# Per-batch bias semaphores and a new SBUF overlay for the layer-0 weights and activations in the raw Bass two-layer conditional MLP kernel

A Trainium2 kernel in raw Bass, reviewed for correctness before it was run.

## The reference

~~~python
import numpy as np
import jax
import jax.numpy as jnp
def _softmax(x, axis=-1):
    return jax.nn.softmax(x, axis=axis)
def _gelu(x):
    return jax.nn.gelu(x, approximate=True)
def _silu(x):
    return jax.nn.silu(x)
def _sigmoid(x):
    return jax.nn.sigmoid(x)
def _layernorm(x, axis=-1, eps=1e-05):
    m = jnp.mean(x, axis=axis, keepdims=True)
    v = jnp.var(x, axis=axis, keepdims=True)
    return (x - m) / jnp.sqrt(v + eps)
def _scatter_add(tgt, idx, src, axis=0):
    return tgt.at[idx].add(src)
def _segment_sum(src, seg, n):
    return jax.ops.segment_sum(src, seg, n)
kernel_name = 'mk_cond_resid_d2_seqx_r4_7130ee'
def setup_inputs(seed: int=0):
    np.random.seed(seed)
    _w = jnp.asarray
    def _rec_inputs():
        import jax
        import jax.numpy as jnp
        _rk = jax.random.key(seed)
        x = -0.0003929 + 0.9999 * jax.random.normal(jax.random.fold_in(_rk, 1), (2, 1024, 256), jnp.float32)
        _lenS = 1024 - jax.random.randint(jax.random.fold_in(_rk, 7), (2,), 0, max(1, 1024 // 4) + 1, jnp.int32)
        _lenS2 = 1024 - jax.random.randint(jax.random.fold_in(_rk, 8), (2,), 0, max(1, 1024 // 4) + 1, jnp.int32)
        itok_B_0_63 = jax.random.randint(jax.random.fold_in(_rk, 11), (2,), 0, 64, jnp.int32)
        itok_B_0_2 = jax.random.randint(jax.random.fold_in(_rk, 12), (2,), 0, 3, jnp.int32)
        return (x, itok_B_0_63, itok_B_0_2)
    x, itok_B_0_63, itok_B_0_2 = _rec_inputs()
    def _L0_cond_setup():
        import jax, jax.numpy as jnp
        import numpy as np
        NUM_CATEGORIES = 64
        INPUT_DIM = 256
        HIDDEN_DIM = 256
        B = 64
        S = 64
        key = jax.random.key(seed)
        kx, kc, kw = jax.random.split(key, 3)
        x = jax.random.normal(kx, (B, S, INPUT_DIM), dtype=jnp.float32)
        cat_ids = jax.random.randint(kc, (B,), 0, NUM_CATEGORIES, dtype=jnp.int32)
        W = 0.02 * jax.random.normal(kw, (NUM_CATEGORIES, INPUT_DIM, HIDDEN_DIM), dtype=jnp.float32)
        b = jnp.zeros((NUM_CATEGORIES, HIDDEN_DIM), dtype=jnp.float32)
        return {'x': x, 'cat_ids': cat_ids, 'W': W, 'b': b}
    _L0_cond_all = _L0_cond_setup()
    _L0_cond_in = {k: v for k, v in _L0_cond_all.items() if k in ('W', 'b')}
    del _L0_cond_all
    def _L1_cond_setup():
        import jax, jax.numpy as jnp
        import numpy as np
        B, S, D, F, E = (8, 512, 256, 1024, 5)
        def _dense(x, wi_, wo_):
            return jax.nn.relu(x @ wi_) @ wo_
        key = jax.random.key(seed)
        ks = jax.random.split(key, 9)
        sc = 0.02
        return {'hidden_states': jax.random.normal(ks[0], (B, S, D), jnp.float32), 'type_label': jax.random.randint(ks[1], (B,), 0, E, jnp.int32), 'wi': jax.random.normal(ks[2], (E, D, F), jnp.float32) * sc, 'wo': jax.random.normal(ks[3], (E, F, D), jnp.float32) * sc, 'swi': jax.random.normal(ks[4], (2, D, F), jnp.float32) * sc, 'swo': jax.random.normal(ks[5], (2, F, D), jnp.float32) * sc, 'g1': jax.random.normal(ks[6], (3 * D, D), jnp.float32) * sc, 'g2': jax.random.normal(ks[7], (D, 3), jnp.float32) * sc}
    _L1_cond_all = _L1_cond_setup()
    _L1_cond_in = {k: v for k, v in _L1_cond_all.items() if k in ('wi', 'wo', 'swi', 'swo', 'g1', 'g2')}
    del _L1_cond_all
    return {'x': x, 'itok_B_0_63': itok_B_0_63, 'itok_B_0_2': itok_B_0_2, 'L0_cond_W': _L0_cond_in['W'], 'L0_cond_b': _L0_cond_in['b'], 'L1_cond_wi': _L1_cond_in['wi'], 'L1_cond_wo': _L1_cond_in['wo'], 'L1_cond_swi': _L1_cond_in['swi'], 'L1_cond_swo': _L1_cond_in['swo'], 'L1_cond_g1': _L1_cond_in['g1'], 'L1_cond_g2': _L1_cond_in['g2']}
def reference(x, itok_B_0_63, itok_B_0_2, L0_cond_W, L0_cond_b, L1_cond_wi, L1_cond_wo, L1_cond_swi, L1_cond_swo, L1_cond_g1, L1_cond_g2):
    import jax
    import jax.numpy as jnp
    def _L0_cond_ref(x, cat_ids, W, b):
        import jax, jax.numpy as jnp
        import numpy as np
        NUM_CATEGORIES = 64
        INPUT_DIM = 256
        HIDDEN_DIM = 256
        B = 64
        S = 64
        selected_W = W[cat_ids]
        selected_b = b[cat_ids]
        out = jnp.einsum('bsd,bdh->bsh', x, selected_W) + selected_b[:, None, :]
        return out
    def _L1_cond_ref(hidden_states, type_label, wi, wo, swi, swo, g1, g2):
        import jax, jax.numpy as jnp
        import numpy as np
        B, S, D, F, E = (8, 512, 256, 1024, 5)
        def _dense(x, wi_, wo_):
            return jax.nn.relu(x @ wi_) @ wo_
        x = hidden_states
        s0 = _dense(x, swi[0], swo[0])
        s1 = _dense(x, swi[1], swo[1])
        wi_sel = wi[type_label]
        wo_sel = wo[type_label]
        h = jax.nn.relu(jnp.einsum('bsd,bdf->bsf', x, wi_sel))
        eo = jnp.einsum('bsf,bfd->bsd', h, wo_sel)
        gate_in = jnp.concatenate([eo[:, 0], s0[:, 0], s1[:, 0]], axis=-1)
        w = jax.nn.softmax(jax.nn.relu(gate_in @ g1) @ g2, axis=-1)
        w = w[:, :, None, None]
        return eo * w[:, 0] + s0 * w[:, 1] + s1 * w[:, 2]
    x = x + _L0_cond_ref(x, itok_B_0_63, L0_cond_W, L0_cond_b)
    x = x + _L1_cond_ref(x, itok_B_0_2, L1_cond_wi, L1_cond_wo, L1_cond_swi, L1_cond_swo, L1_cond_g1, L1_cond_g2)
    return x
_drawn_inputs = setup_inputs
def setup_inputs(seed=0):
    import zlib
    import numpy as np
    out = dict(_drawn_inputs(seed))
    spreads = {'L0_cond_b': (0.0, 0.1)}
    factors = {'L1_cond_g1': 67.871, 'L1_cond_g2': 8.0, 'L1_cond_swi': 2.811}
    for name, (base, spread) in spreads.items():
        noise = np.random.default_rng([zlib.crc32(name.encode()), seed]).standard_normal(out[name].shape)
        drawn = base * np.exp(spread * noise) if base else spread * noise
        out[name] = jnp.asarray(drawn.astype(out[name].dtype))
    for name, factor in factors.items():
        out[name] = (out[name] * factor).astype(out[name].dtype)
    return out
~~~

## The kernel before

This version failed with a semaphore race:

~~~text
SemaphoreRace: SP (I-140) increments semaphore 112:bias_loaded from 16 to 32 and is not ordered after DVE (I-1262)'s wait for it >= 16, which can be met by SP (I-77) (incremented it to 16) and also by this update: on hardware the wait may pass after either.
~~~

~~~python
from contextlib import ExitStack
import concourse.bass as bass
from concourse import mybir
P = 128
F32 = mybir.dt.float32
F32R = mybir.dt.float32r
I32 = mybir.dt.int32
ALU = mybir.AluOpType
ACT = mybir.ActivationFunctionType
AX = mybir.AxisListType
TOK = 512
DC = 2
SHARED = 2
GROUPS = 4
DIRECT = 2
WARMUP = 16
SLOTS = 3
RAW_A21, RAW_S = 896, 1024
RAW = RAW_S + 4 * P
WO, A11, A12, A22, S1, S2, S3, S4 = 0, 512, 640, 768, 896, 1024, 1152, 1280
A21 = S1
SPLIT = S4 + P
PLAIN = A22 + P
PAIRS = [((0, 0), (0, 1)), ((1, 1), (1, 0)), ((0, 0), (1, 0)), ((1, 1), (0, 1))]
PASSES = [(0, 0), (0, 1), (1, 2), (2, 2), (1, 3), (2, 3)]
KEPT = 4
N = len(PASSES) * GROUPS
PAD = 40
PARTS = [(0, 0, 0), (0, 0, 1), (0, 1, 1), (1, 1, 0), (1, 1, 1), (1, 0, 1)]
ORDER = [0, 2, 1, 3]
NTH = [1, 3, 2, 4]
def build(nc, x_t, cat_w, cat_b, mlp_w, mlp_ids, cat_ids, g1, g2, out_t):
    B, _, _, S = x_t.shape
    D = DC * P
    HALVES = S // TOK
    CATS = cat_w.shape[0]
    BANKS = mlp_w.shape[0]
    EXPERTS = BANKS - SHARED
    assert B == 2 and HALVES == 2
    with ExitStack() as ctx:
        def sb(name, shape, dt=F32, within=ctx):
            return within.enter_context(nc.sbuf_tensor(name, shape, dt))
        def psum(name):
            return ctx.enter_context(nc.psum_tensor(name, [P, TOK], F32))
        def sem(name):
            return ctx.enter_context(nc.semaphore(name))
        x1 = sb("x1", [P, B, HALVES, DC, TOK])
        part_hi = sb("part_hi", [P, len(PARTS), TOK], F32R)
        part_lo = sb("part_lo", [P, len(PARTS), TOK], F32R)
        t_raw = sb("t_raw", [P, 4, TOK])
        t_hi = sb("t_hi", [P, 2, 4, TOK], F32R)
        t_lo = sb("t_lo", [P, 2, 4, TOK], F32R)
        staged = sb("staged", [P, 2, RAW])
        m_hi = sb("m_hi", [P, SLOTS, SPLIT], F32R)
        m_lo = sb("m_lo", [P, SLOTS, SPLIT], F32R)
        kept = sb("kept", [P, 3, TOK])
        g1_sb = sb("g1_sb", [P, 3 * DC, D])
        g2_sb = sb("g2_sb", [P, DC, 3])
        bias = sb("bias", [P, B, DC])
        ones = sb("ones", [P, P])
        gate_part = sb("gate_part", [P, B, D])
        gate_h = sb("gate_h", [P, B * DC])
        logit_half = sb("logit_half", [P, B, 3])
        logit_part = sb("logit_part", [P, B, 3])
        neg_max = sb("neg_max", [P, B])
        exps = sb("exps", [P, B, 3])
        exp_sum = sb("exp_sum", [P, B])
        inv_sum = sb("inv_sum", [P, B])
        mix = sb("mix", [P, B, 3])
        table = sb("table", [P, 1])
        sb("fill", [P, PAD])
        with ExitStack() as early:
            x_hi = sb("x_hi", [P, B, HALVES, DC, TOK], F32R, early)
            x_lo = sb("x_lo", [P, B, HALVES, DC, TOK], F32R, early)
            w_raw = sb("w_raw", [P, B, DC * D], F32, early)
            w_hi = sb("w_hi", [P, B, DC * D], F32R, early)
            w_lo = sb("w_lo", [P, B, DC * D], F32R, early)
        y = sb("y", [P, KEPT, 2, DC * TOK])
        h_hi = sb("h_hi", [P, 2, 4, TOK], F32R)
        h_lo = sb("h_lo", [P, 2, 4, TOK], F32R)
        acc = [[psum(f"acc{s}{d}") for d in range(DC)] for s in range(2)]
        chain = psum("chain")
        left = psum("left")
        right = psum("right")
        corner = psum("corner")
        hidden = [left, chain, corner, right]
        x_loaded = [[[sem(f"x_loaded{b}{t}{d}") for d in range(DC)] for t in range(HALVES)] for b in range(B)]
        w_loaded = [[sem(f"w_loaded{b}{d}") for d in range(DC)] for b in range(B)]
        bias_loaded = sem("bias_loaded")
        staged_loaded = [sem(f"staged_loaded{i}") for i in range(2)]
        wo_loaded = [sem(f"wo_loaded{i}") for i in range(DIRECT)]
        g_loaded = sem("g_loaded")
        ones_ready = sem("ones_ready")
        x_hi_ready = [sem(f"x_hi_ready{b}") for b in range(B)]
        x_first_hi = sem("x_first_hi")
        x_split = [[sem(f"x_split{b}{t}") for t in range(HALVES)] for b in range(B)]
        w_hi_ready = sem("w_hi_ready")
        w_split = [sem(f"w_split{b}") for b in range(B)]
        layer0_done = sem("layer0_done")
        x1_ready = sem("x1_ready")
        part_hi_ready = sem("part_hi_ready")
        part_split = sem("part_split")
        b12_hi_ready = sem("b12_hi_ready")
        b12_split = sem("b12_split")
        t_ready = sem("t_ready")
        t_hi_ready = sem("t_hi_ready")
        t_split = sem("t_split")
        sums_ready = sem("sums_ready")
        m_hi_ready = sem("m_hi_ready")
        m_split = sem("m_split")
        direct_done = sem("direct_done")
        chain_done = sem("chain_done")
        left_done = sem("left_done")
        right_done = sem("right_done")
        kept_ready = sem("kept_ready")
        hidden_ready = sem("hidden_ready")
        h_hi_ready = sem("h_hi_ready")
        h_split = sem("h_split")
        outputs_done = sem("outputs_done")
        y_first = sem("y_first")
        y_second = sem("y_second")
        gate_sums = sem("gate_sums")
        gate_hidden_done = sem("gate_hidden_done")
        gate_steps = sem("gate_steps")
        logits_done = sem("logits_done")
        neg_max_ready = sem("neg_max_ready")
        exps_ready = sem("exps_ready")
        inv_ready = sem("inv_ready")
        mix_ready = sem("mix_ready")
        added = [[sem(f"added{b}{t}") for t in range(HALVES)] for b in range(B)]
        last_added = sem("last_added")
        out_written = sem("out_written")
        def x1_part(b, t, d):
            return x1[:, b, t, d, :]
        def x1_tile(b, t):
            return x1[:, b, t, :, :].rearrange("p d n -> p (d n)")
        def x_part(tensor, b, t, d):
            return tensor[:, b, t, d, :]
        def y_part(q, side, d):
            return y[:, q, side, d * TOK:(d + 1) * TOK]
        def part_no(tile, d):
            return PARTS.index((*tile, d))
        def load_x(eng, b, t):
            for d in range(DC):
                eng.dma_start(x1_part(b, t, d), x_t[b][:, d, t * TOK:(t + 1) * TOK]).then_inc(x_loaded[b][t][d], 16)
        def group_weights(bank, j, columns):
            return mlp_w[bank, j % GROUPS:j % GROUPS + 1, :, columns].rearrange("a k p n -> p (a k n)")
        def load_group(eng, bank, j):
            if j < DIRECT:
                eng.dma_start(staged[:, j % 2, A11:RAW_S], group_weights(bank, j, slice(A11, RAW_S))).then_inc(staged_loaded[j % 2], 16)
                eng.dma_start(staged[:, j % 2, WO:A11], group_weights(bank, j, slice(WO, A11))).then_inc(wo_loaded[j], 16)
            else:
                eng.dma_start(staged[:, j % 2, 0:RAW_S], group_weights(bank, j, slice(0, RAW_S))).then_inc(staged_loaded[j % 2], 16)
        def nth(j, i):
            return i + 1 if j < DIRECT else NTH[i]
        def first_part(j):
            return j + 1 if j < DIRECT else 2 * j + 1
        def second_part(j):
            return DIRECT + j + 1 if j < DIRECT else 2 * j + 2
        def before(j, each):
            return (j - DIRECT) * each
        def tile_used(j, i):
            return 8 * j + DC * (i + 1)
        def acc_done(q, side, d):
            return 8 * (q * GROUPS + GROUPS - 1) + 4 * side + DC + d + 1
        block = ctx.enter_context(nc.Block())
        @block.sync
        def _(sp):
            def load_layer0(b):
                cat = sp.value_load(cat_ids[0:1, b:b + 1], min_val=0, max_val=CATS - 1)
                for d in range(DC):
                    sp.dma_start(w_raw[:, b, d * D:(d + 1) * D], cat_w[bass.ds(cat, 1), :, d].rearrange("a p n -> p (a n)")
                                 ).then_inc(w_loaded[b][d], 16)
                sp.dma_start(bias[:, b, :], cat_b[bass.ds(cat, 1)].rearrange("a p d -> p (a d)")).then_inc(bias_loaded, 16)
            load_layer0(0)
            for q, (kind, _) in enumerate(PASSES):
                if kind == 0:
                    mlp = sp.value_load(mlp_ids[0:1, q:q + 1], min_val=0, max_val=EXPERTS - 1)
                    bank = bass.ds(mlp, 1)
                else:
                    bank = slice(EXPERTS + kind - 1, EXPERTS + kind)
                for j in range(q * GROUPS, (q + 1) * GROUPS):
                    if j >= 2:
                        sp.wait_ge(m_split, second_part(j - 2))
                    load_group(sp, bank, j)
                    if j == 1:
                        for t in range(HALVES):
                            load_x(sp, 1, t)
                        load_layer0(1)
                if q == 0:
                    sp.dma_start(g1_sb[:], g1).then_inc(g_loaded, 16)
                    sp.dma_start(g2_sb[:], g2).then_inc(g_loaded, 16)
            for b in range(B):
                sp.wait_ge(added[b][0], 3)
                sp.dma_start(out_t[b, :, :, 0:TOK], x1[:, b, 0, :, :]).then_inc(out_written, 16)
            for n, (b, t) in enumerate(PAIRS[PASSES[-1][1]]):
                for d in range(DC):
                    sp.wait_ge(last_added, n * DC + d + 1)
                    sp.dma_start(out_t[b, :, d, t * TOK:(t + 1) * TOK], x1_part(b, t, d)).then_inc(out_written, 16)
            sp.wait_ge(out_written, 16 * (B + 2 * DC))
        @block.gpsimd
        def _(pool):
            def subtract(out, a, b):
                return nc.gpsimd.tensor_tensor(out, a, b, ALU.subtract)
            def split_first(j, second):
                at, to = (WO, A11) if second else (A11, RAW_S)
                pool.wait_ge(m_hi_ready, second_part(j) if second else first_part(j))
                subtract(m_lo[:, j % SLOTS, at:to], staged[:, j % 2, at:to], m_hi[:, j % SLOTS, at:to].bitcast(F32)).then_inc(m_split, 1)
            def split_group(j):
                raw = staged[:, j % 2, :]
                pool.wait_ge(staged_loaded[j % 2], 16 * (j // 2 + 1))
                a11, a12, a22, a21 = (raw[:, at:at + P] for at in (A11, A12, A22, RAW_A21))
                s1, s2, s3, s4 = (raw[:, RAW_S + i * P:RAW_S + (i + 1) * P] for i in range(4))
                n = before(j, 4)
                nc.gpsimd.tensor_tensor(s1, a21, a22, ALU.add).then_inc(sums_ready, 1)
                subtract(s3, a11, a21).then_inc(sums_ready, 1)
                pool.wait_ge(sums_ready, n + 1)
                subtract(s2, s1, a11).then_inc(sums_ready, 1)
                pool.wait_ge(sums_ready, n + 3)
                subtract(s4, a12, s2).then_inc(sums_ready, 1)
                pool.wait_ge(m_hi_ready, first_part(j))
                subtract(m_lo[:, j % SLOTS, 0:PLAIN], raw[:, 0:PLAIN], m_hi[:, j % SLOTS, 0:PLAIN].bitcast(F32)).then_inc(m_split, 1)
                pool.wait_ge(m_hi_ready, second_part(j))
                subtract(m_lo[:, j % SLOTS, S1:SPLIT], raw[:, RAW_S:RAW], m_hi[:, j % SLOTS, S1:SPLIT].bitcast(F32)).then_inc(m_split, 1)
            def pair_sums(pair):
                (b, t), (c, u) = PAIRS[pair]
                t1, t2, t3, t4 = (t_raw[:, i, :] for i in range(4))
                if pair:
                    pool.wait_ge(t_split, 4 * pair)
                subtract(t1, x1_part(c, u, 0), x1_part(b, t, 0)).then_inc(t_ready, 1)
                pool.wait_ge(t_ready, 4 * pair + 1)
                subtract(t2, x1_part(c, u, 1), t1).then_inc(t_ready, 1)
                subtract(t3, x1_part(c, u, 1), x1_part(c, u, 0)).then_inc(t_ready, 1)
                pool.wait_ge(t_ready, 4 * pair + 2)
                subtract(t4, x1_part(b, t, 1), t2).then_inc(t_ready, 1)
            def split_sums(pair):
                for i in range(4):
                    pool.wait_ge(t_hi_ready, 4 * pair + i + 1)
                    subtract(t_lo[:, pair % 2, i, :], t_raw[:, i, :], t_hi[:, pair % 2, i, :].bitcast(F32)).then_inc(t_split, 1)
            split_first(0, False)
            split_first(1, False)
            for d in range(DC):
                pool.wait_ge(x_hi_ready[1], d + 1)
                subtract(x_part(x_lo, 1, 0, d), x1_part(1, 0, d), x_part(x_hi, 1, 0, d).bitcast(F32)).then_inc(x_split[1][0], 1)
            split_first(0, True)
            split_first(1, True)
            pool.wait_ge(x1_ready, 4)
            pair_sums(0)
            for j in range(DIRECT, N):
                split_group(j)
                if j in (3, 5, 9):
                    pair = (3, 5, 9).index(j) + 1
                    pool.wait_ge(x1_ready, 8)
                    pair_sums(pair)
                if j in (4, 7, 11):
                    split_sums((4, 7, 11).index(j) + 1)
        @block.scalar
        def _(act):
            def split_first_hi(j, second):
                at, to = (WO, A11) if second else (A11, RAW_S)
                if second:
                    act.wait_ge(wo_loaded[j], 16)
                else:
                    act.wait_ge(staged_loaded[j % 2], 16)
                nc.scalar.copy(m_hi[:, j % SLOTS, at:to], staged[:, j % 2, at:to]).then_inc(m_hi_ready, 1)
            def split_hi(j):
                if j >= SLOTS:
                    act.wait_ge(outputs_done, tile_used(j - SLOTS, 3))
                act.wait_ge(staged_loaded[j % 2], 16 * (j // 2 + 1))
                nc.scalar.copy(m_hi[:, j % SLOTS, 0:PLAIN], staged[:, j % 2, 0:PLAIN]).then_inc(m_hi_ready, 1)
            def split_hi_sums(j):
                act.wait_ge(sums_ready, before(j + 1, 4))
                nc.scalar.copy(m_hi[:, j % SLOTS, S1:SPLIT], staged[:, j % 2, RAW_S:RAW]).then_inc(m_hi_ready, 1)
            def x_hi_of(b, t, d):
                act.wait_ge(x_loaded[b][t][d], 16)
                nc.scalar.copy(x_part(x_hi, b, t, d), x1_part(b, t, d)).then_inc(x_hi_ready[b], 1)
            def w_hi_of(b, d):
                act.wait_ge(w_loaded[b][d], 16)
                nc.scalar.copy(w_hi[:, b, d * D:(d + 1) * D], w_raw[:, b, d * D:(d + 1) * D]).then_inc(w_hi_ready, 1)
            def part_hi_of(n):
                b, t, d = PARTS[n]
                act.wait_ge(x1_ready, b * 4 + t * DC + d + 1)
                nc.scalar.copy(part_hi[:, n, :], x1_part(b, t, d)).then_inc(part_hi_ready, 1)
            def keep(j, n):
                act.wait_ge(chain_done, before(j, 4) + n + 1)
                if j > DIRECT:
                    act.wait_ge(hidden_ready, before(j, 3))
                nc.scalar.copy(kept[:, n, :], chain[:]).then_inc(kept_ready, 1)
            def hidden_hi(j, i):
                if j >= 2:
                    act.wait_ge(outputs_done, tile_used(j - 2, i))
                if j < DIRECT:
                    act.wait_ge(direct_done, 4 * j + i + 1)
                elif i == 1:
                    act.wait_ge(chain_done, before(j, 4) + 4)
                else:
                    act.wait_ge(hidden_ready, before(j, 3) + {0: 1, 2: 2, 3: 3}[i])
                nc.scalar.activation(h_hi[:, j % 2, i, :], hidden[i][:], ACT.Relu).then_inc(h_hi_ready, 1)
            def t_hi_of(pair, i):
                if pair >= 2:
                    act.wait_ge(right_done, before((pair - 1) * GROUPS, 2))
                act.wait_ge(t_ready, 4 * pair + i + 1)
                nc.scalar.copy(t_hi[:, pair % 2, i, :], t_raw[:, i, :]).then_inc(t_hi_ready, 1)
            load_x(act, 0, 0)
            act.wait_ge(ones_ready, 1)
            nc.scalar.activation(table[:], ones[:, 0:1], ACT.Relu)
            load_x(act, 0, 1)
            for d in range(DC):
                w_hi_of(0, d)
            for d in range(DC):
                x_hi_of(0, 1, d)
            split_first_hi(0, False)
            part_hi_of(0)
            part_hi_of(1)
            act.wait_ge(x1_ready, 3)
            nc.scalar.copy(t_hi[:, 1, 0, :], x1_part(0, 1, 0)).then_inc(b12_hi_ready, 1)
            part_hi_of(2)
            split_first_hi(1, False)
            hidden_hi(0, 0)
            x_hi_of(1, 0, 0)
            hidden_hi(0, 1)
            x_hi_of(1, 0, 1)
            hidden_hi(0, 2)
            split_first_hi(0, True)
            hidden_hi(0, 3)
            for d in range(DC):
                w_hi_of(1, d)
            split_first_hi(1, True)
            for d in range(DC):
                x_hi_of(1, 1, d)
            for i in range(4):
                hidden_hi(1, i)
            for n in range(4):
                t_hi_of(0, n)
            split_hi(DIRECT)
            split_hi_sums(DIRECT)
            for j in range(DIRECT, N):
                keep(j, 0)
                if j + 1 < N:
                    split_hi(j + 1)
                keep(j, 1)
                hidden_hi(j, 0)
                if j + 1 < N:
                    split_hi_sums(j + 1)
                keep(j, 2)
                hidden_hi(j, 2)
                hidden_hi(j, 1)
                hidden_hi(j, 3)
                q = j // GROUPS - 1
                if j % GROUPS == 0 and 0 <= q < KEPT:
                    for d in range(DC):
                        act.wait_ge(outputs_done, acc_done(q, 0, d))
                        nc.scalar.copy(y_part(q, 0, d), acc[0][d][:]).then_inc(y_first, 1)
                if j == 2:
                    for n in range(3, 6):
                        part_hi_of(n)
                for pair, first in ((1, 2), (2, 5), (3, 9)):
                    if j in (first, first + 1):
                        for n in range((j - first) * 2, (j - first) * 2 + 2):
                            t_hi_of(pair, n)
                if j == 4 * GROUPS + 3:
                    act.wait_ge(logits_done, 1)
                    act.wait_ge(neg_max_ready, 1)
                    for b in range(B):
                        nc.scalar.activation(exps[:, b, :], left[:, 8 + b * 3:11 + b * 3], ACT.Exp, bias=neg_max[:, b:b + 1],
                                             accum_out=exp_sum[:, b:b + 1]).then_inc(exps_ready, 1)
        @block.vector
        def _(dve):
            def subtract(out, a, b):
                return nc.vector.tensor_tensor(out, a, b, ALU.subtract)
            def make_x1(b, t, d):
                dve.wait_ge(layer0_done, b * 4 + t * DC + d + 1)
                nc.vector.scalar_tensor_tensor(out=x1_part(b, t, d), in0=acc[t][d][:], scalar=bias[:, b, d:d + 1],
                                               in1=x1_part(b, t, d), op0=ALU.add, op1=ALU.add).then_inc(x1_ready, 1)
            def part_lo_of(n):
                dve.wait_ge(part_hi_ready, n + 1)
                subtract(part_lo[:, n, :], x1_part(*PARTS[n]), part_hi[:, n, :].bitcast(F32)).then_inc(part_split, 1)
            def hidden_lo(j, i):
                dve.wait_ge(h_hi_ready, 4 * j + nth(j, i))
                nc.vector.scalar_tensor_tensor(out=h_lo[:, j % 2, i, :], in0=hidden[i][:], scalar=0.0,
                                               in1=h_hi[:, j % 2, i, :].bitcast(F32), op0=ALU.max, op1=ALU.subtract
                                               ).then_inc(h_split, 1)
            def add_kept(out, product, n):
                nc.vector.tensor_tensor(out[:], product[:], kept[:, n, :], ALU.add).then_inc(hidden_ready, 1)
            def gate_partial(q):
                kind, pair = PASSES[q]
                for side, (b, t) in enumerate(PAIRS[pair]):
                    if t:
                        continue
                    for d in range(DC):
                        row = g1_sb[:, kind * DC + d, :]
                        first_token = y[:, q, side, d * TOK:d * TOK + 1]
                        if side == 0:
                            dve.wait_ge(y_first, q * DC + d + 1)
                        else:
                            dve.wait_ge(y_second, q * DC + d + 1)
                        if kind == 0 and d == 0:
                            dve.wait_ge(g_loaded, 32)
                            nc.vector.tensor_scalar(gate_part[:, b, :], row, first_token, None, ALU.mult).then_inc(gate_sums, 1)
                        else:
                            dve.wait_ge(gate_sums, gate_count[0])
                            nc.vector.scalar_tensor_tensor(out=gate_part[:, b, :], in0=row, scalar=first_token,
                                                           in1=gate_part[:, b, :], op0=ALU.mult, op1=ALU.add
                                                           ).then_inc(gate_sums, 1)
                        gate_count[0] += 1
            gate_count = [0]
            def gate_logits():
                dve.wait_ge(gate_hidden_done, 1)
                nc.vector.tensor_scalar(gate_h[:], left[:, 0:B * DC], 0.0, None, ALU.max).then_inc(gate_steps, 1)
                dve.wait_ge(gate_steps, 1)
                for b in range(B):
                    nc.vector.tensor_scalar(logit_half[:, b, :], g2_sb[:, 0, :], gate_h[:, b * DC:b * DC + 1], None,
                                            ALU.mult).then_inc(gate_steps, 1)
                for b in range(B):
                    dve.wait_ge(gate_steps, b + 2)
                    nc.vector.scalar_tensor_tensor(out=logit_part[:, b, :], in0=g2_sb[:, 1, :],
                                                   scalar=gate_h[:, b * DC + 1:b * DC + 2], in1=logit_half[:, b, :],
                                                   op0=ALU.mult, op1=ALU.add).then_inc(gate_steps, 1)
            def gate_max():
                dve.wait_ge(logits_done, 1)
                nc.vector.tensor_reduce(neg_max[:], left[:, 8:8 + B * 3].rearrange("p (b k) -> p b k", b=B), AX.X, ALU.max,
                                        negate=True).then_inc(neg_max_ready, 1)
            def gate_softmax():
                dve.wait_ge(exps_ready, B)
                nc.vector.reciprocal(inv_sum[:], exp_sum[:]).then_inc(inv_ready, 1)
                dve.wait_ge(inv_ready, 1)
                for b in range(B):
                    nc.vector.tensor_scalar(mix[:, b, :], exps[:, b, :], inv_sum[:, b:b + 1], None, ALU.mult).then_inc(mix_ready, 1)
                dve.wait_ge(mix_ready, B)
            def add_tile(q, side):
                kind, pair = PASSES[q]
                b, t = PAIRS[pair][side]
                if kind and t == 0:
                    dve.wait_ge(added[b][t], kind)
                nc.vector.scalar_tensor_tensor(out=x1_tile(b, t), in0=y[:, q, side, :], scalar=mix[:, b, kind:kind + 1],
                                               in1=x1_tile(b, t), op0=ALU.mult, op1=ALU.add).then_inc(added[b][t], 1)
            def add_acc(q, side, d):
                kind, pair = PASSES[q]
                b, t = PAIRS[pair][side]
                dve.wait_ge(outputs_done, acc_done(q, side, d))
                if kind == 1:
                    dve.wait_ge(added[b][t], 1)
                else:
                    dve.wait_ge(added[b][t], 2 + d)
                nc.vector.scalar_tensor_tensor(out=x1_part(b, t, d), in0=acc[side][d][:], scalar=mix[:, b, kind:kind + 1],
                                               in1=x1_part(b, t, d), op0=ALU.mult, op1=ALU.add
                                               ).then_inc(last_added if kind == 2 else added[b][t], 1)
            def w_lo_of(b, d):
                dve.wait_ge(w_hi_ready, b * DC + d + 1)
                at = slice(d * D, (d + 1) * D)
                subtract(w_lo[:, b, at], w_raw[:, b, at], w_hi[:, b, at].bitcast(F32)).then_inc(w_split[b], 1)
            def x_lo_of(b, t, d):
                dve.wait_ge(x_hi_ready[b], b * t * DC + d + 1)
                subtract(x_part(x_lo, b, t, d), x1_part(b, t, d), x_part(x_hi, b, t, d).bitcast(F32)).then_inc(x_split[b][t], 1)
            nc.vector.memset(ones[:], 1.0).then_inc(ones_ready, 1)
            for d in range(DC):
                dve.wait_ge(x_loaded[0][0][d], 16)
                nc.vector.tensor_copy(x_part(x_hi, 0, 0, d), x1_part(0, 0, d)).then_inc(x_first_hi, 1)
                dve.wait_ge(x_first_hi, d + 1)
                subtract(x_part(x_lo, 0, 0, d), x1_part(0, 0, d), x_part(x_hi, 0, 0, d).bitcast(F32)).then_inc(x_split[0][0], 1)
            for d in range(DC):
                w_lo_of(0, d)
            for d in range(DC):
                x_lo_of(0, 1, d)
            dve.wait_ge(bias_loaded, 16)
            make_x1(0, 0, 0)
            make_x1(0, 0, 1)
            part_lo_of(0)
            part_lo_of(1)
            make_x1(0, 1, 0)
            make_x1(0, 1, 1)
            dve.wait_ge(b12_hi_ready, 1)
            subtract(t_lo[:, 1, 0, :], x1_part(0, 1, 0), t_hi[:, 1, 0, :].bitcast(F32)).then_inc(b12_split, 1)
            part_lo_of(2)
            for i in range(4):
                hidden_lo(0, i)
            for d in range(DC):
                w_lo_of(1, d)
            for d in range(DC):
                x_lo_of(1, 1, d)
            dve.wait_ge(bias_loaded, 32)
            make_x1(1, 0, 0)
            for i in range(4):
                hidden_lo(1, i)
            make_x1(1, 0, 1)
            make_x1(1, 1, 0)
            make_x1(1, 1, 1)
            for i in range(4):
                dve.wait_ge(t_hi_ready, i + 1)
                subtract(t_lo[:, 0, i, :], t_raw[:, i, :], t_hi[:, 0, i, :].bitcast(F32)).then_inc(t_split, 1)
            for j in range(DIRECT, N):
                q = (j - 1) // GROUPS - 1
                dve.wait_ge(left_done, before(j, 1) + 1)
                dve.wait_ge(kept_ready, before(j, 3) + 1)
                add_kept(left, left, 0)
                if j % GROUPS == 1 and q >= 0:
                    for d in range(DC):
                        if q < KEPT:
                            dve.wait_ge(outputs_done, acc_done(q, 1, d))
                            nc.vector.tensor_copy(y_part(q, 1, d), acc[1][d][:]).then_inc(y_second, 1)
                        else:
                            add_acc(q, 1, d)
                hidden_lo(j, 0)
                dve.wait_ge(right_done, before(j, 2) + 1)
                dve.wait_ge(kept_ready, before(j, 3) + 3)
                add_kept(corner, right, 2)
                hidden_lo(j, 2)
                if j == KEPT * GROUPS + GROUPS:
                    add_acc(KEPT, 0, 0)
                dve.wait_ge(right_done, before(j, 2) + 2)
                add_kept(right, right, 1)
                hidden_lo(j, 1)
                if j == KEPT * GROUPS + GROUPS:
                    add_acc(KEPT, 0, 1)
                hidden_lo(j, 3)
                if j == 2:
                    for n in range(3, 6):
                        part_lo_of(n)
                if j % GROUPS == 1 and 0 <= q < KEPT:
                    gate_partial(q)
                if j == KEPT * GROUPS + 2:
                    gate_logits()
                if j == KEPT * GROUPS + 3:
                    gate_max()
                    gate_softmax()
                    add_tile(0, 1)
                    add_tile(1, 0)
                if j == KEPT * GROUPS + 5:
                    add_tile(0, 0)
                    add_tile(1, 1)
                if j == KEPT * GROUPS + 6:
                    add_tile(2, 0)
                    add_tile(2, 1)
                if j == KEPT * GROUPS + 7:
                    add_tile(3, 0)
                    add_tile(3, 1)
            for side in range(2):
                for d in range(DC):
                    add_acc(len(PASSES) - 1, side, d)
        @block.tensor
        def _(pe):
            def three(out, w, at, slot, hi, lo, start, stop):
                for n, (half, moving) in enumerate(((m_hi, hi), (m_hi, lo), (m_lo, hi))):
                    last = nc.tensor.matmul(out[:], half[:, slot, at:at + P], moving, start=(start and n == 0),
                                            stop=(stop and n == 2), skip_group_check=True)
                return last
            def layer0(b, t, d):
                for i in range(DC):
                    at = i * D + d * P
                    for n, (w, x) in enumerate(((w_hi, x_hi), (w_hi, x_lo), (w_lo, x_hi))):
                        if t == d == n == 0:
                            pe.wait_ge(w_hi_ready, b * DC + i + 1)
                        if d == n == 0:
                            pe.wait_ge(x_split[b][t], i + 1)
                        if t == d == 0 and n == 2:
                            pe.wait_ge(w_split[b], i + 1)
                        if b and i == n == 0:
                            pe.wait_ge(x1_ready, t * DC + d + 1)
                        last = nc.tensor.matmul(acc[t][d][:], w[:, b, at:at + P], x_part(x, b, t, i),
                                                start=(i == n == 0), stop=(i == DC - 1 and n == 2))
                last.then_inc(layer0_done, 1)
            def part(n):
                return part_hi[:, n, :], part_lo[:, n, :]
            def t_sum(pair, i):
                return t_hi[:, pair % 2, i, :], t_lo[:, pair % 2, i, :]
            def direct(j, i):
                slot = j % SLOTS
                if i == 0:
                    pe.wait_ge(m_split, first_part(j))
                if j == i == 0:
                    pe.wait_ge(part_split, 2)
                if j == 0 and i == 2:
                    pe.wait_ge(b12_split, 1)
                    pe.wait_ge(part_split, 3)
                if j:
                    pe.wait_ge(h_split, 4 * (j - 1) + nth(j - 1, i))
                blocks = (A11, A12) if i in (0, 3) else (A21, A22)
                if i < 2:
                    moving = (part(0), part(1))
                else:
                    moving = (t_sum(1, 0), part(2))
                three(hidden[i], m_hi, blocks[0], slot, *moving[0], True, False)
                three(hidden[i], m_hi, blocks[1], slot, *moving[1], False, True).then_inc(direct_done, 1)
            def product(j, n):
                q = j // GROUPS
                pair = PASSES[q][1]
                alpha, beta = PAIRS[pair]
                new_pair = j % GROUPS == 0 or j == DIRECT
                slot = j % SLOTS
                if n == 1:
                    pe.wait_ge(m_split, first_part(j))
                    pe.wait_ge(h_split, 4 * (j - 1) + nth(j - 1, 1))
                    if new_pair:
                        pe.wait_ge(part_split, 1 + max(part_no(alpha, 0), part_no(alpha, 1), part_no(beta, 1)))
                    three(chain, m_hi, A11, slot, *part(part_no(alpha, 0)), True, True).then_inc(chain_done, 1)
                if n == 2:
                    if j == KEPT * GROUPS + 3:
                        pe.wait_ge(gate_steps, 1)
                    if j == KEPT * GROUPS + 4:
                        pe.wait_ge(neg_max_ready, 1)
                        pe.wait_ge(exps_ready, B)
                    three(left, m_hi, A12, slot, *part(part_no(alpha, 1)), True, True).then_inc(left_done, 1)
                if n == 6:
                    if new_pair:
                        pe.wait_ge(t_split, 4 * pair + 2)
                    pe.wait_ge(m_split, second_part(j))
                    pe.wait_ge(kept_ready, before(j, 3) + 1)
                    three(chain, m_hi, S2, slot, *t_sum(pair, 1), False, True).then_inc(chain_done, 1)
                if n == 5:
                    pe.wait_ge(h_split, 4 * (j - 1) + nth(j - 1, 3))
                    three(right, m_hi, S1, slot, *t_sum(pair, 0), True, True).then_inc(right_done, 1)
                if n == 7:
                    if new_pair:
                        pe.wait_ge(t_split, 4 * pair + 3)
                    pe.wait_ge(kept_ready, before(j, 3) + 2)
                    three(chain, m_hi, S3, slot, *t_sum(pair, 2), False, True).then_inc(chain_done, 1)
                if n == 4:
                    if new_pair:
                        pe.wait_ge(t_split, 4 * pair + 4)
                    pe.wait_ge(kept_ready, before(j, 3) + 3)
                    three(chain, m_hi, A22, slot, *t_sum(pair, 3), False, True).then_inc(chain_done, 1)
                if n == 3:
                    pe.wait_ge(hidden_ready, before(j, 3) + 2)
                    three(right, m_hi, S4, slot, *part(part_no(beta, 1)), False, True).then_inc(right_done, 1)
            def output(j, u):
                i, d = u // DC, u % DC
                side, f = i // 2, (0, 1, 1, 0)[i]
                q = j // GROUPS
                first, final = j % GROUPS == 0 and i in (0, 2), j % GROUPS == GROUPS - 1 and i in (1, 3)
                if d == 0:
                    pe.wait_ge(h_split, 4 * j + nth(j, i))
                if u == 0 and j < DIRECT:
                    pe.wait_ge(m_split, second_part(j))
                if first:
                    if q == 0:
                        pe.wait_ge(x1_ready, 4 + side * DC + d + 1)
                    elif q <= KEPT:
                        pe.wait_ge((y_first, y_second)[side], (q - 1) * DC + d + 1)
                    else:
                        b, t = PAIRS[PASSES[q][1]][side]
                        pe.wait_ge(added[b][t], 2 + d)
                last = three(acc[side][d], m_hi, WO + f * D + d * P, j % SLOTS,
                             h_hi[:, j % 2, i, :], h_lo[:, j % 2, i, :], first, final)
                last.then_inc(outputs_done, 1)
            pe.wait_ge(ones_ready, 1)
            for _ in range(WARMUP):
                nc.tensor.matmul(left[:, 0:P], ones[:], ones[:], start=True, stop=True)
            def layer0_of(b):
                for t in range(HALVES):
                    for d in range(DC):
                        layer0(b, t, d)
            layer0_of(0)
            for j in range(DIRECT):
                for i in range(4):
                    direct(j, i)
            layer0_of(1)
            for u in range(8):
                output(0, u)
            for j in range(DIRECT, N):
                product(j, 1)
                product(j, 2)
                output(j - 1, 0)
                product(j, 6)
                product(j, 5)
                output(j - 1, 1)
                product(j, 7)
                output(j - 1, 2)
                output(j - 1, 3)
                if j == KEPT * GROUPS + 2:
                    pe.wait_ge(h_split, 4 * j + NTH[0])
                    pe.wait_ge(gate_sums, 12)
                    for b in range(B):
                        for d in range(DC):
                            last = nc.tensor.matmul(left[:, b * DC + d:b * DC + d + 1], gate_part[:, b, d * P:(d + 1) * P],
                                                    ones[:, 0:1], start=True, stop=True)
                    last.then_inc(gate_hidden_done, 1)
                if j == KEPT * GROUPS + 3:
                    pe.wait_ge(h_split, 4 * j + NTH[0])
                    pe.wait_ge(gate_steps, 1 + 2 * B)
                    nc.tensor.matmul(left[:, 8:8 + B * 3], ones[:], logit_part[:].rearrange("p b k -> p (b k)"),
                                     start=True, stop=True).then_inc(logits_done, 1)
                product(j, 4)
                product(j, 3)
                for u in range(4, 8):
                    output(j - 1, u)
            for u in range(8):
                output(N - 1, u)
def kernel(x, itok_B_0_63, itok_B_0_2, L0_cond_W, L0_cond_b, L1_cond_wi, L1_cond_wo, L1_cond_swi, L1_cond_swo,
           L1_cond_g1, L1_cond_g2):
    import numpy as np
    import concourse.bacc as bacc
    from concourse.bass_utils import run_bass_kernel_spmd
    B, S, D = x.shape
    E, _, F = L1_cond_wi.shape
    K = F // (2 * P)
    def feature_major(a, axis):
        a = np.asarray(a)
        return np.swapaxes(a.reshape(*a.shape[:axis], -1, P, *a.shape[axis + 1:]), axis, axis + 1)
    wi = np.concatenate([np.asarray(L1_cond_wi), np.asarray(L1_cond_swi)])
    wo = np.concatenate([np.asarray(L1_cond_wo), np.asarray(L1_cond_swo)])
    n = len(wi)
    wi = wi.reshape(n, DC, P, K, 2, P).transpose(0, 3, 4, 1, 2, 5)
    wo = wo.reshape(n, K, 2, P, D).transpose(0, 1, 3, 2, 4).reshape(n, K, P, 2 * D)
    mlp_w = np.concatenate([wo, wi[:, :, 0, 0], wi[:, :, 0, 1], wi[:, :, 1, 1], wi[:, :, 1, 0]], axis=-1)
    arrays = {
        "x_t": np.asarray(x).reshape(B, S, DC, P).transpose(0, 3, 2, 1),
        "cat_w": feature_major(L0_cond_W, 1),
        "cat_b": feature_major(L0_cond_b, 1),
        "mlp_w": mlp_w,
        "mlp_ids": np.asarray(itok_B_0_2)[None],
        "cat_ids": np.asarray(itok_B_0_63)[None],
        "g1": feature_major(L1_cond_g1, 0),
        "g2": feature_major(L1_cond_g2, 0),
    }
    arrays = {name: np.ascontiguousarray(a) for name, a in arrays.items()}
    nc = bacc.Bacc("TRN2", target_bir_lowering=False, num_devices=1)
    aps = [nc.dram_tensor(name, a.shape, mybir.dt.from_np(a.dtype), kind="ExternalInput").ap()
           for name, a in arrays.items()]
    out_t = nc.dram_tensor("out_t", (B, P, DC, S), F32, kind="ExternalOutput").ap()
    build(nc, *aps, out_t)
    result = run_bass_kernel_spmd(nc, [arrays], core_ids=[0])
    got = result.results[0]["out_t"]
    return np.ascontiguousarray(got.transpose(0, 3, 2, 1)).reshape(B, S, D)
~~~

## The change

The kernel runs a per-batch category linear layer with residual, then an expert plus two shared MLPs mixed by a softmax gate. Matmuls use float32r hi/lo splits and a Winograd-form Strassen scheme. This version gives each batch's bias load its own semaphore. It also moves the short-lived layer-0 weight buffers under `kept` and `g1_sb`, which are needed only later, so that `h_hi` and `h_lo` get space of their own. The `g1` load is held until all layer-0 matmuls have finished, so that it can reuse those bytes.

~~~diff
--- before.py
+++ after.py
@@ -52,8 +52,12 @@
         t_lo = sb("t_lo", [P, 2, 4, TOK], F32R)
         staged = sb("staged", [P, 2, RAW])
         m_hi = sb("m_hi", [P, SLOTS, SPLIT], F32R)
         m_lo = sb("m_lo", [P, SLOTS, SPLIT], F32R)
+        with ExitStack() as early:
+            w_raw = sb("w_raw", [P, B, DC * D], F32, early)
+            w_hi = sb("w_hi", [P, B, DC * D], F32R, early)
+            w_lo = sb("w_lo", [P, B, DC * D], F32R, early)
         kept = sb("kept", [P, 3, TOK])
         g1_sb = sb("g1_sb", [P, 3 * DC, D])
         g2_sb = sb("g2_sb", [P, DC, 3])
         bias = sb("bias", [P, B, DC])
@@ -68,26 +72,23 @@
         inv_sum = sb("inv_sum", [P, B])
         mix = sb("mix", [P, B, 3])
         table = sb("table", [P, 1])
         sb("fill", [P, PAD])
+        h_hi = sb("h_hi", [P, 2, 4, TOK], F32R)
+        h_lo = sb("h_lo", [P, 2, 4, TOK], F32R)
         with ExitStack() as early:
             x_hi = sb("x_hi", [P, B, HALVES, DC, TOK], F32R, early)
             x_lo = sb("x_lo", [P, B, HALVES, DC, TOK], F32R, early)
-            w_raw = sb("w_raw", [P, B, DC * D], F32, early)
-            w_hi = sb("w_hi", [P, B, DC * D], F32R, early)
-            w_lo = sb("w_lo", [P, B, DC * D], F32R, early)
         y = sb("y", [P, KEPT, 2, DC * TOK])
-        h_hi = sb("h_hi", [P, 2, 4, TOK], F32R)
-        h_lo = sb("h_lo", [P, 2, 4, TOK], F32R)
         acc = [[psum(f"acc{s}{d}") for d in range(DC)] for s in range(2)]
         chain = psum("chain")
         left = psum("left")
         right = psum("right")
         corner = psum("corner")
         hidden = [left, chain, corner, right]
         x_loaded = [[[sem(f"x_loaded{b}{t}{d}") for d in range(DC)] for t in range(HALVES)] for b in range(B)]
         w_loaded = [[sem(f"w_loaded{b}{d}") for d in range(DC)] for b in range(B)]
-        bias_loaded = sem("bias_loaded")
+        bias_loaded = [sem(f"bias_loaded{b}") for b in range(B)]
         staged_loaded = [sem(f"staged_loaded{i}") for i in range(2)]
         wo_loaded = [sem(f"wo_loaded{i}") for i in range(DIRECT)]
         g_loaded = sem("g_loaded")
         ones_ready = sem("ones_ready")
@@ -170,9 +171,9 @@
                 cat = sp.value_load(cat_ids[0:1, b:b + 1], min_val=0, max_val=CATS - 1)
                 for d in range(DC):
                     sp.dma_start(w_raw[:, b, d * D:(d + 1) * D], cat_w[bass.ds(cat, 1), :, d].rearrange("a p n -> p (a n)")
                                  ).then_inc(w_loaded[b][d], 16)
-                sp.dma_start(bias[:, b, :], cat_b[bass.ds(cat, 1)].rearrange("a p d -> p (a d)")).then_inc(bias_loaded, 16)
+                sp.dma_start(bias[:, b, :], cat_b[bass.ds(cat, 1)].rearrange("a p d -> p (a d)")).then_inc(bias_loaded[b], 16)
             load_layer0(0)
             for q, (kind, _) in enumerate(PASSES):
                 if kind == 0:
                     mlp = sp.value_load(mlp_ids[0:1, q:q + 1], min_val=0, max_val=EXPERTS - 1)
@@ -187,8 +188,9 @@
                         for t in range(HALVES):
                             load_x(sp, 1, t)
                         load_layer0(1)
                 if q == 0:
+                    sp.wait_ge(layer0_done, B * HALVES * DC)
                     sp.dma_start(g1_sb[:], g1).then_inc(g_loaded, 16)
                     sp.dma_start(g2_sb[:], g2).then_inc(g_loaded, 16)
             for b in range(B):
                 sp.wait_ge(added[b][0], 3)
@@ -461,9 +463,9 @@
             for d in range(DC):
                 w_lo_of(0, d)
             for d in range(DC):
                 x_lo_of(0, 1, d)
-            dve.wait_ge(bias_loaded, 16)
+            dve.wait_ge(bias_loaded[0], 16)
             make_x1(0, 0, 0)
             make_x1(0, 0, 1)
             part_lo_of(0)
             part_lo_of(1)
@@ -477,9 +479,9 @@
             for d in range(DC):
                 w_lo_of(1, d)
             for d in range(DC):
                 x_lo_of(1, 1, d)
-            dve.wait_ge(bias_loaded, 32)
+            dve.wait_ge(bias_loaded[1], 16)
             make_x1(1, 0, 0)
             for i in range(4):
                 hidden_lo(1, i)
             make_x1(1, 0, 1)
~~~

## The check

The check is the build for the chip, then a run in the instruction-level simulator with its race detector on. The run must end, and the outputs must be finite and agree with the reference within bounds. The ways it can end:

A. it passes
B. a data race: two accesses to the same memory (SBUF, PSUM or DRAM) that nothing orders, a PSUM bank conflict among them
C. a semaphore race: a wait that different increments can meet, or an increment or clear that is not ordered with a wait and can change what the wait sees
D. deadlock or hang: instructions wait on each other for ever, whether the build finds the cycle, the simulator stops, or the run times out
E. NaN or inf turns up in an output or on the way
F. wrong values: finite, but they differ from the reference by more than the check allows
G. a read of memory that was never written or still holds another tile's data, or an access out of bounds
H. the build refuses the kernel: no space, an operand or instruction that the hardware rules do not allow, or a check of the builder such as low-precision accumulation
I. the chip stops the program with an error

## The review, before the run

**Overlay arithmetic (bytes per partition).**
- `x1` through `m_lo` take 128000. `w_raw`, `w_hi` and `w_lo` (4096 each) fill 128000–140288.
- After the stack closes, `kept` (6144) takes 128000–134144 and `g1_sb` (6144) takes 134144–140288.
- `kept` therefore covers `w_raw` and `w_hi[0]`, and `g1_sb` covers `w_hi[1]` and `w_lo`. `g2_sb`, `bias` and `ones` lie above.
- `y` (32768) exactly covers `x_hi` and `x_lo`. `h_hi` and `h_lo` share with nothing.
- The peak is about 208.7 kB, the same sum as before and under the roughly 208 KiB (212992 bytes) the Trainium skill's SBUF page gives as usable.

**`g1_sb` over `w_hi[1]`/`w_lo`: least trusted.** The DMA follows `sp.wait_ge(layer0_done, B * HALVES * DC)`, which is 8, and PE increments exactly 8 times. Before that, PE waited on `w_split[1]` (DVE done), and DVE had waited on `w_hi_ready` (ACT done). Every old access is ordered.

Could this wait deadlock? Eight needs `layer0_of(1)`: `x` and `w` of batch 1, `m_split` up to 2, `part_split` up to 3, `b12_split`, `h_split` up to 4 and `x1_ready` up to 4. SP has already issued groups 0–3, and group 4 is not needed. There is no cycle. `gate_partial(0)` needs `g_loaded` only at j=5.

**`kept` over `w_raw`/`w_hi[0]`.** The first write, `keep(2, 0)`, waits `chain_done` ≥ 1. That matmul follows `layer0_of(1)` on PE, which waited on both `w_split` semaphores. Safe.

**`y` over `x_hi`/`x_lo`.** The first writes wait on `outputs_done`, after every layer-0 matmul. Pool and DVE readers are covered by `x_split`. Safe.

**DMA semaphores.**
- `bias_loaded[b]` now has one increment and one wait at 16, which closes the earlier race.
- `x_loaded`, `w_loaded` and `wo_loaded` have one DMA each.
- `staged_loaded[j%2]`: load j waits `m_split` ≥ `second_part(j-2)`. Pool reaches that only after ACT's wait on the earlier value and, for groups 2 and later, its own.
- `g_loaded` (two DMAs, wait 32) and `out_written` (six DMAs, wait 96) wait for the full total only.

**Compute semaphores.** Only `t_split` has two incrementing engines: DVE for pair 0, then Pool. Pool waits `t_split` ≥ 4 in `pair_sums(1)`. Its first increment also follows `t_hi_of(1,0)`, which comes after `hidden_hi(2,3)` and so after PE's waits in `product(2,4)`. Ordered.

**PSUM.**
- `chain` is rewritten only after `kept_ready` +1/+2/+3, and for the next group after `h_split` 4(j-1)+3 (4(j-1)+2 after a direct group).
- `right` is accumulated again only after `hidden_ready` +2.
- `left` at the gate is guarded by `h_split`, `gate_steps`, `neg_max_ready` and `exps_ready`.
- `acc` reuse waits on `x1_ready` 5..8, then `y_first`/`y_second`, then `added` ≥ 2+d. For (1,1) and (0,1), `added` reaches 1 from `add_tile` and 2, 3 from `add_acc`.

**Rings.** `m_hi` has three slots, guarded by `tile_used(j-3, 3)`. `h_hi` has two, guarded by `tile_used(j-2, i)`. `t_hi` is guarded by `right_done` 4 and 12, the last use of pairs 0 and 1.

**Gate counts.** `gate_sums` ends at 12, `gate_steps` at 5 and `added[b][0]` at 3, all matching their waits. Same-engine reads after writes on DVE and Pool have semaphore waits, direct or through another engine.

**Values.** T4 is B21−T2, so C21 = U3+P4. Block order, `f` order (0,1,1,0), `PARTS` lookups and host packing agree with the reference. Three-term splits keep near-fp32 accuracy. The four gate matmuls each set `start` on one bank; this clears bits, not data, as the Trainium skill's PSUM page says, and none of them accumulates.

**Uninitialised reads.** None found: direct groups read only columns 0..1023 of `m_hi`, all written.

The residual risk is an ordering subtlety of the detector or a tolerance.

A 84%, B 5%, C 4%, D 2%, E 1%, F 2%, G 1%, H 1%, I 0%

Forecast: A

## The result

The version passed the check. It also gave the right result on a Trainium2 chip.

## Why

**The earlier race is closed.** The earlier run stopped because SP's second bias load raised `bias_loaded` from 16 to 32 with nothing ordering it after DVE's wait for 16. Now each load ends in `.then_inc(bias_loaded[b], 16)`. DVE waits `bias_loaded[0]` and `bias_loaded[1]` at 16 each, and each semaphore gets one DMA, so only one load can meet each wait. Splitting the increment but leaving the old wait for 32 would have hung DVE. That slip was not run.

**`g1_sb` over `w_hi[1]` and `w_lo`.** The three weight buffers take 3 × 4096 = 12288 bytes, and `kept` plus `g1_sb` take 2 × 6144 = 12288. The second 6144 bytes hold batch 1 of `w_hi` and all of `w_lo`. The `g1` load follows `sp.wait_ge(layer0_done, B * HALVES * DC)`, which is 8, and PE raises `layer0_done` once for each of eight `layer0` calls. PE's waits on `w_split` put DVE's subtractions before those matmuls, and DVE's wait on `w_hi_ready` puts ACT's copies earlier still.

Without that line, the last order on SP would be `m_split` ≥ 4, from loading group 3. ACT's `w_hi_of(1, d)` comes before that, but `w_lo_of(1, d)` on DVE and `layer0_of(1)` on PE do not, so the load could overwrite live weights. A wait for 4 would cover batch 0 only. Neither was run.

**The new wait does not close a cycle.** In SP's code, batch 1's `load_x` and `load_layer0(1)` stand at `j == 1`, before the wait. `layer0_of(1)` needs those loads, the two direct groups and `x1_ready` up to 4. It needs neither `g1` nor group 4. Had the batch 1 loads come after the wait, SP would have waited for matmuls whose inputs it had not yet loaded. The first user of `g1_sb`, `gate_partial(0)`, runs at j = 5, behind `dve.wait_ge(g_loaded, 32)`.

**`kept` over `w_raw` and `w_hi[0]`.** The first write is `keep(2, 0)`, behind `act.wait_ge(chain_done, before(j, 4) + n + 1)`. That count comes from `product(2, 1)`, which follows `layer0_of(1)` on PE.

**`h_hi` and `h_lo` have their own space.** Previously `y` covered `x_hi` and `x_lo`, and `h_hi` began where `w_raw` began. By the printed sizes, `h_hi[:, 0, 1, :]` lay on batch 1 of `w_raw`. ACT runs `hidden_hi(0, 1)` before `w_hi_of(1, d)`, so that overlay could not have held either. The earlier run named only the semaphore race, so this second conflict is read from the code and not confirmed by a run. The total is unchanged, about 208.7 kB per partition, because `h` moved out and the weights moved under `kept` and `g1_sb`.

**PSUM.** `chain` accumulates products 1, 6, 7 and 4, and ACT copies it between them. Each later product waits for `kept_ready`, and the next group's opening product waits for the third `h_split` of the group before (for group 2, which follows a direct group, the second). `right` is added to again only after `hidden_ready` +2.

**What is not settled.** No run leaves out a single part of this change, so the need for each wait rests on reading. The size of the numerical margin is not shown, nor is the effect of the later `g1` load on speed.

## On a chip

The Trainium skill's DMA page says each participating engine adds its own part of the 16, so two loads in flight on one semaphore can meet a wait between them. Giving each bias load its own semaphore removes that case in the code, and the chip run gave the right result. Whether every other timing is as good rests on the code's waits, not on that one run.

## The review in hindsight

The forecast was right. The deciding step was the overlay sum followed by "The DMA follows `sp.wait_ge(layer0_done, B * HALVES * DC)`, which is 8, and PE increments exactly 8 times", together with "SP has already issued groups 0–3"; the batch 1 loads, which the review does not place by name, stand between groups 1 and 2 in that code. The first shows that the `g1_sb` overlay is ordered, the second that the order costs no deadlock.

The semaphore part also went beyond the one that had failed: it asked of `staged_loaded`, `g_loaded`, `out_written` and `t_split` whether a later increment could meet an earlier wait, which is the kind of fault the earlier run reported.

There is one small omission. The review compares the total size with the old layout but does not say what the old layout put under `h_hi`. Laying the old offsets side by side shows `h_hi[:, 0, 1, :]` on batch 1 of `w_raw`, which explains why the buffers moved. It does not affect the forecast.

## What to carry to other kernels

When two DMAs increment one semaphore, any one of these is enough: wait only for the full total, order the second after every wait on the first, or give each its own semaphore. When a buffer moves under another, compute the byte ranges per batch and slot, then find for each new writer a wait that follows the last reader and the last writer of those bytes on every engine. For a wait added to a DMA-issuing engine, list the loads issued by that engine that the awaited work needs and check that they all stand earlier in that engine's code.
